# A change to a kernel

A Trainium2 kernel in Tile for eight cores. Each change is traced through the code before it is run; then its result is given, and at the end why.

## The inputs

From the reference program:

~~~python
kernel_name = 'mk_conv_seq_d1_conv_nchw128_1b53e5'
~~~

The reference program's inputs, by name, type and shape, before any split over the cores:

~~~text
x: bfloat16 [16, 128, 64, 64]
L0_conv_fc1_w: bfloat16 [256, 128]
L0_conv_fc1_b: bfloat16 [256]
L0_conv_dw_w: bfloat16 [256, 1, 3, 3]
L0_conv_dw_b: bfloat16 [256]
L0_conv_in_proj_w: bfloat16 [512, 256]
L0_conv_in_proj_b: bfloat16 [512]
L0_conv_x_proj_w: bfloat16 [2, 48, 256]
L0_conv_dt_proj_w: bfloat16 [2, 256, 16]
L0_conv_dt_proj_b: bfloat16 [2, 256]
L0_conv_A_log: bfloat16 [2, 256, 16]
L0_conv_Ds: bfloat16 [2, 256]
L0_conv_out_norm_w: bfloat16 [256]
L0_conv_out_norm_b: bfloat16 [256]
L0_conv_out_proj_w: bfloat16 [256, 256]
L0_conv_out_proj_b: bfloat16 [256]
L0_conv_norm_w: bfloat16 [256]
L0_conv_norm_b: bfloat16 [256]
L0_conv_fc2_w: bfloat16 [128, 256]
L0_conv_fc2_b: bfloat16 [128]
~~~

## The kernel

This version passes the check below.

~~~python
from contextlib import ExitStack
import concourse.bass as bass
import concourse.tile as tile
from concourse import mybir
from concourse.masks import make_identity
F32 = mybir.dt.float32
BF = mybir.dt.bfloat16
A = mybir.AluOpType
ACT = mybir.ActivationFunctionType
AX = mybir.AxisListType
TC = 128
NT = 32
NU = 16
CH = 512
GC = 16
NG = 128 // GC
def input_shard_spec():
    return {"x": (("core_a", "core_b", "hbm"), None, None, None)}
def kernel(tc, ins, outs):
    nc = tc.nc
    P = 128
    w = {k[len("L0_conv_"):]: v for k, v in ins.items() if k.startswith("L0_conv_")}
    x = ins["x"]
    out_v = outs[0].rearrange("(r b) c h w -> b c r (h w)", b=2)
    with ExitStack() as es:
        es.enter_context(nc.allow_non_contiguous_dma(reason="small parameter loads"))
        es.enter_context(nc.allow_low_precision(reason="bf16 activations"))
        pool = lambda name, bufs, space=None: es.enter_context(
            tc.tile_pool(name=name, bufs=bufs, **({"space": space} if space else {})))
        cst = pool("cst", 1)
        wk = pool("wk", 2)
        mn = pool("mn", 2)
        dr = pool("dr", 1, bass.MemoryType.DRAM)
        psA = pool("psA", 2, bass.MemoryType.PSUM)
        psY = pool("psY", 1, bass.MemoryType.PSUM)
        psF = pool("psF", 3, bass.MemoryType.PSUM)
        def ps():
            return psF.tile([P, CH], F32, name="psf")
        def big(name, shape=(P, 2, CH)):
            return wk.tile(list(shape), BF, name=name, tag="big", bufs=8)
        def small(name, shape=(P, CH)):
            return wk.tile(list(shape), BF, name=name, tag="small", bufs=4)
        uD = [dr.tile([8, P, TC], BF, name=f"uD{t}") for t in range(NT)]
        dtD = [dr.tile([8, P, TC], BF, name=f"dtD{t}") for t in range(NT)]
        bcD = [dr.tile([4, 2, 16, TC], BF, name=f"bcD{t}") for t in range(NT)]
        yD = [dr.tile([P, 8, TC], BF, name=f"yD{t}") for t in range(NU)]
        xiD = [dr.tile([P, 2, CH], BF, name=f"xiD{f}") for f in range(NU)]
        zD = [dr.tile([P, 2, CH], BF, name=f"zD{f}") for f in range(NU)]
        live = {}
        def a_load(f):
            xt = big("xt", (P, 2, 2, 256))
            rows = []
            for sl, lb in ((0, f), (1, NT - 1 - f)):
                r0, r1 = max(0, 2 * lb - 1), min(64, 2 * lb + 3)
                rows.append((r0 - (2 * lb - 1), r1 - r0))
                nc.sync.dma_start(out=xt[:, sl, :, 0:(r1 - r0) * 64],
                                  in_=x[:, :, r0:r1, :].rearrange("b c h w -> c b (h w)"))
            live["xt", f] = (xt, rows)
        s1 = small("s1", (P, 2, P))
        nc.scalar.dma_start(out=s1[:], in_=w["fc1_w"][:, :].rearrange("(h p) c -> p h c", p=P))
        a_load(0)
        ident = cst.tile([P, P], BF, name="ident")
        make_identity(nc, ident[:])
        vecs = [("dw_w", 18), ("fc1_b", 2), ("dw_b", 2), ("in_proj_b", 4), ("dt_proj_b", 4), ("out_norm_w", 2),
                ("out_norm_b", 2), ("out_proj_b", 2), ("norm_w", 2), ("norm_b", 2), ("fc2_b", 1), ("Ds", 4)]
        nv = sum(n for _, n in vecs)
        n1 = sum(n for _, n in vecs[:5])
        vb = cst.tile([P, nv], BF, name="vb")
        vf = cst.tile([P, nv], F32, name="vf")
        col = {}
        o = 0
        for name, n in vecs:
            col[name] = o
            o += n
        def load_vecs(part):
            for i, (name, n) in enumerate(part):
                o = col[name]
                if name == "dw_w":
                    nc.sync.dma_start(out=vb[:, o:o + n].rearrange("p (h t) -> p h t", h=2),
                                      in_=w["dw_w"][:, :, :, :].rearrange("(h p) o y x -> p h (o y x)", p=P))
                    continue
                src = w[name][:].rearrange("(h p) -> p h", p=P) if len(w[name].shape) == 1 else \
                    w[name][:, :].rearrange("k (h p) -> p (k h)", p=P)
                nc.sync.dma_start(out=vb[:, o:o + n], in_=src)
        load_vecs(vecs[:5])
        nc.vector.tensor_copy(vf[:, 0:n1], vb[:, 0:n1])
        def vec(name, i=0):
            return vf[:, col[name] + i:col[name] + i + 1]
        def transposed(dst, src_ap, rows, copy=nc.scalar.copy):
            p0 = ps()
            nc.tensor.matmul(p0[:, 0:rows], src_ap, ident[0:rows, 0:rows], start=True, stop=True)
            copy(dst, p0[:, 0:rows])
        stg = big("stg", (P, 4, 256))
        nc.sync.dma_start(out=stg[:], in_=w["in_proj_w"][:, :].rearrange("(h p) c -> p h c", p=P))
        s2 = small("s2", (48, 2, 256))
        nc.sync.dma_start(out=s2[:], in_=w["x_proj_w"][:, :, :].rearrange("k d c -> d k c"))
        s3 = small("s3", (P, 2, 2, 16))
        nc.sync.dma_start(out=s3[:], in_=w["dt_proj_w"][:, :, :].rearrange("k (h p) r -> p k h r", p=P))
        al = small("al", (P, P))
        for s in range(8):
            k, h = s // 4, s % 2
            nc.sync.dma_start(out=al[s * 16:(s + 1) * 16, :],
                              in_=w["A_log"][k, h * P:(h + 1) * P, :].rearrange("(c g) n -> c (g n)", g=8))
        pads = [cst.tile([P, 2, 2, 2, 4, 66], BF, name=f"pad{i}") for i in range(1)]
        for t in pads:
            nc.vector.memset(t[:], 0.0)
        fc1T = cst.tile([P, 256], BF, name="fc1T")
        for h in range(2):
            transposed(fc1T[:, h * P:(h + 1) * P], s1[:, h, :], P, nc.vector.tensor_copy)
        diag = cst.tile([P, 2, 9, P], BF, name="diag")
        for h in range(2):
            for t in range(9):
                i = col["dw_w"] + h * 9 + t
                nc.vector.tensor_scalar(diag[:, h, t, :], ident[:], vf[:, i:i + 1], None, A.mult)
        def a_fc1(f, sl):
            pad = pads[0]
            xt, rows = live["xt", f]
            d0, nr = rows[sl]
            for h in range(2):
                p0 = ps()
                pv = p0[:, 0:2 * nr * 64]
                nc.tensor.matmul(pv, fc1T[:, h * P:(h + 1) * P], xt[:, sl, :, 0:nr * 64], start=True, stop=True)
                if d0 > 0:
                    nc.vector.memset(pad[:, h, sl, :, 0:d0, :], 0.0)
                if d0 + nr < 4:
                    nc.vector.memset(pad[:, h, sl, :, d0 + nr:4, :], 0.0)
                if nr == 4:
                    nc.scalar.activation(pad[:, h, sl, :, :, 1:65].rearrange("p b r c -> p (b r) c"),
                                         pv.rearrange("p (r c) -> p r c", c=64), ACT.Identity, bias=vec("fc1_b", h))
                else:
                    for b in range(2):
                        nc.scalar.activation(pad[:, h, sl, b, d0:d0 + nr, 1:65],
                                             pv.rearrange("p (b r c) -> p b r c", b=2, c=64)[:, b],
                                             ACT.Identity, bias=vec("fc1_b", h))
        def a_conv(f):
            pad = pads[0]
            banks = live["conv", f] = []
            for h in range(2):
                p0 = ps()
                for t in range(9):
                    dy, dx = t // 3, t % 3
                    nc.tensor.matmul(p0[:], diag[:, h, t, :],
                                     pad[:, h, :, :, dy:dy + 2, dx:dx + 64].rearrange("p s b r c -> p (s b) r c"),
                                     start=t == 0, stop=t == 8)
                banks.append(p0)
        def a_silu(f):
            h2 = live["h2", f] = big("h2")
            for h, p0 in enumerate(live.pop(("conv", f))):
                nc.scalar.activation(h2[:, h, :], p0[:], ACT.Silu, bias=vec("dw_b", h))
        def b_in(f):
            h2 = live["h2", f]
            xi = live["xi", f] = big("xi")
            zz = big("zz")
            for o in range(4):
                p0 = ps()
                for ci in range(2):
                    nc.tensor.matmul(p0[:], inT[:, ci, o * P:(o + 1) * P], h2[:, ci, :], start=ci == 0, stop=ci == 1)
                nc.scalar.activation((xi if o < 2 else zz)[:, o % 2, :], p0[:], ACT.Silu, bias=vec("in_proj_b", o))
            nc.sync.dma_start(out=xiD[f][:], in_=xi[:])
            nc.sync.dma_start(out=zD[f][:], in_=zz[:])
        def rev(k, ap):
            return ap if k == 0 else ap[:, ::-1]
        def b_xp(f, k):
            xi = live["xi", f]
            p0 = ps()
            for ci in range(2):
                nc.tensor.matmul(p0[:], xpT[:, k, ci, :], rev(k, xi[:, ci, :]), start=ci == 0, stop=ci == 1)
            dbl = live["dbl", f, k] = small("dbl")
            nc.scalar.copy(dbl[:], p0[:])
            for sl, t in ((0, f), (1, NT - 1 - f)):
                nc.sync.dma_start(out=bcD[t][k * 2:k * 2 + 2].rearrange("b a n t -> (a n) b t"),
                                  in_=dbl[16:48, sl * 2 * TC:(sl + 1) * 2 * TC].rearrange("p (b t) -> p b t", b=2))
        def c_dt(f):
            xi = live["xi", f]
            du = wk.tile([P, 2, 2, 8, TC], BF, name="du", tag="huge", bufs=1)
            dt, ut = du[:, 0], du[:, 1]
            for k in range(2):
                dbl = live["dbl", f, k]
                for h in range(2):
                    p1 = ps()
                    nc.tensor.matmul(p1[:], dtT[:, k, h, :], dbl[:], start=True, stop=True)
                    sv = lambda t: t[:, :, k * 4:k * 4 + 4, :].rearrange("p s (b h) t -> p s b h t", h=2)[:, :, :, h, :]
                    nc.scalar.activation(sv(dt), p1[:].rearrange("p (s b t) -> p s b t", s=2, b=2), ACT.Softplus,
                                         bias=vec("dt_proj_b", k * 2 + h))
                    nc.vector.tensor_tensor(sv(ut), sv(dt), rev(k, xi[:, h, :]).rearrange("p (s b t) -> p s b t", s=2, b=2), A.mult)
            nc.sync.dma_start(out=dtD[f][:, :, :].rearrange("s c t -> c s t"), in_=dt[:, 0, :, :])
            live["du", f] = (dt, ut)
        def c_store(f):
            dt, ut = live.pop(("du", f))
            g = NT - 1 - f
            for dst, src in ((uD[f], ut[:, 0, :, :]), (dtD[g], dt[:, 1, :, :]), (uD[g], ut[:, 1, :, :])):
                nc.sync.dma_start(out=dst[:, :, :].rearrange("s c t -> c s t"), in_=src)
        a_fc1(0, 0)
        a_fc1(0, 1)
        a_conv(0)
        a_silu(0)
        inT = cst.tile([P, 2, 512], BF, name="inT", tag="inT")
        for o in range(4):
            for ci in range(2):
                transposed(inT[:, ci, o * P:(o + 1) * P], stg[:, o, ci * P:(ci + 1) * P], P,
                           nc.scalar.copy if ci else nc.vector.tensor_copy)
        b_in(0)
        xpT = cst.tile([P, 2, 2, P], BF, name="xpT")
        nc.gpsimd.memset(xpT[:], 0.0)
        for k in range(2):
            for ci in range(2):
                transposed(xpT[:, k, ci, 0:48], s2[:, k, ci * P:(ci + 1) * P], 48, nc.vector.tensor_copy)
        dtT = cst.tile([P, 2, 2, P], BF, name="dtT")
        nc.gpsimd.memset(dtT[:], 0.0)
        for k in range(2):
            for h in range(2):
                p0 = ps()
                nc.tensor.matmul(p0[0:16, 0:P], s3[:, k, h, :], ident[:], start=True, stop=True)
                nc.vector.tensor_copy(dtT[0:16, k, h, :], p0[0:16, 0:P])
        b_xp(0, 0)
        b_xp(0, 1)
        c_dt(0)
        c_store(0)
        an = wk.tile([P, 8, 16], BF, name="an", bufs=1)
        nc.scalar.activation(an[:].rearrange("p g n -> p (g n)"), al[:], ACT.Exp)
        wa = cst.tile([P, 8, 16, 8, 16], BF, name="wa")
        mask = mn.tile([P, 16, 8, 16], BF, name="mask", tag="ub", bufs=4)
        nc.vector.tensor_scalar(mask[:], ident[:].rearrange("p (s c) -> p c s", c=16).unsqueeze(3).broadcast_to([P, 16, 8, 16]),
                                -1.0, None, A.mult)
        for g in range(8):
            nc.vector.tensor_tensor(wa[:, g, :, :, :], mask[:],
                                    an[:, g, :].unsqueeze(1).unsqueeze(1).broadcast_to([P, 16, 8, 16]), A.mult)
        aT = [cst.tile([P, GC, TC + 1], F32, name=f"aT{i}") for i in range(3)]
        for t in aT:
            nc.gpsimd.memset(t[:, :, 0:1], 0.0)
        cX = [cst.tile([P, 8, TC], BF, name=f"cX{i}") for i in range(2)]
        for t in cX:
            nc.gpsimd.memset(t[:], 0.0)
        HB = [cst.tile([P, P * (TC + 1 + i)], BF, name=f"H{i}") for i in range(2)]
        H = [h[:, 0:P * (TC + 1)].rearrange("p (c t) -> p c t", c=P) for h in HB]
        HL = [HB[1][:, i * P * 65:(i + 1) * P * 65].rearrange("p (c t) -> p c t", c=P) for i in range(2)]
        chunk = {}
        def load_chunk(t):
            dtm = mn.tile([P, 8, TC], BF, name="dtm")
            nc.sync.dma_start(out=dtm[:], in_=dtD[t][:, :, :].rearrange("s (c g) t -> (s c) g t", g=8))
            bp = mn.tile([P, TC], BF, name="bp")
            for s in range(4):
                nc.sync.dma_start(out=bp[s * 32:s * 32 + 32, :],
                                  in_=bcD[t][s, 0, :, :].rearrange("n t -> (n t)").unsqueeze(0).broadcast_to([2, 16 * TC]))
            chunk[t] = (dtm, bp)
        def load_cx(t):
            for s in range(8):
                nc.sync.dma_start(out=cX[t % 2][s * 16:(s + 1) * 16, s, :], in_=bcD[t][s // 2, 1, :, :])
        ubs = {}
        def load_ub(i):
            t, g = divmod(i, NG)
            if t > NT:
                return
            t = min(t, NT - 1)
            ub = ubs[i] = mn.tile([P, GC, TC], BF, name="ub", bufs=4)
            nc.sync.dma_start(
                out=ub[:].rearrange("p c t -> p (c t)"),
                in_=uD[t][:, g * GC:(g + 1) * GC, :].rearrange("s c t -> s (c t)").unsqueeze(1).broadcast_to([8, 16, GC * TC]))
        def group(t, g):
            hc, hp = H[t % 2], H[(t + 1) % 2]
            dtm, bp = chunk[t]
            i = t * NG + g
            ub, at = ubs.pop(i), aT[i % 3]
            for hf in range(2):
                pa = psA.tile([P, 8, TC], F32, name="pa")
                for cg in range(8):
                    nc.tensor.matmul(pa[:, cg, :], wa[:, cg, 2 * g + hf, :, :].rearrange("p s n -> p (s n)"),
                                     dtm[:, cg, :], start=True, stop=True)
                nc.scalar.activation(at[:, hf * 8:hf * 8 + 8, 1:TC + 1], pa[:], ACT.Exp)
            bt = mn.tile([P, GC, TC + 1], BF, name="bt", bufs=3)
            if t == 0:
                nc.gpsimd.memset(bt[:, :, 0:1], 0.0)
            else:
                nc.scalar.copy(bt[:, :, 0:1], hp[:, g * GC:(g + 1) * GC, TC:TC + 1])
            (nc.vector if t == 0 and g < 2 else nc.gpsimd).tensor_tensor(bt[:, :, 1:TC + 1], ub[:], bp[:].unsqueeze(1).broadcast_to([P, GC, TC]), A.mult)
            nc.vector.tensor_tensor_scan(hc[:, g * GC:(g + 1) * GC, :].rearrange("p c t -> p (c t)"),
                                         at[:].rearrange("p c t -> p (c t)"), bt[:].rearrange("p c t -> p (c t)"),
                                         0.0, A.mult, A.add)
            load_ub(i + 3)
        def group_half(g, hf):
            t = NT - 1
            dtm, bp = chunk[t]
            i = (t + hf) * NG + g
            ub = ubs.pop(i)
            at = aT[i % 3][:].rearrange("p c t -> p (c t)")[:, 0:GC * 65]
            atv = at.rearrange("p (c t) -> p c t", c=GC)
            nc.gpsimd.memset(atv[:, :, 0:1], 0.0)
            pa = psA.tile([P, GC, 64], F32, name="pa")
            for c in range(GC):
                nc.tensor.matmul(pa[:, c, :], wa[:, c % 8, 2 * g + c // 8, :, :].rearrange("p s n -> p (s n)"),
                                 dtm[:, c % 8, hf * 64:hf * 64 + 64], start=True, stop=True)
            nc.scalar.activation(atv[:, :, 1:65], pa[:], ACT.Exp)
            bt = mn.tile([P, GC, TC + 1], BF, name="bt", bufs=3)
            bt = bt[:].rearrange("p c t -> p (c t)")[:, 0:GC * 65]
            btv = bt.rearrange("p (c t) -> p c t", c=GC)
            nc.scalar.copy(btv[:, :, 0:1], H[0][:, g * GC:(g + 1) * GC, TC:TC + 1] if hf == 0 else
                           HL[0][:, g * GC:(g + 1) * GC, 64:65])
            nc.gpsimd.tensor_tensor(btv[:, :, 1:65], ub[:, :, hf * 64:hf * 64 + 64],
                                    bp[:, hf * 64:hf * 64 + 64].unsqueeze(1).broadcast_to([P, GC, 64]), A.mult)
            nc.vector.tensor_tensor_scan(HL[hf][:, g * GC:(g + 1) * GC, :].rearrange("p c t -> p (c t)"), at, bt, 0.0, A.mult, A.add)
            load_ub(i + 3)
        yts = {}
        def contract(t, hf, i0, i1):
            if i0 == 0:
                yts["p"] = psY.tile([P, 64, 8], F32, name="yp")
            yp, cx = yts["p"], cX[t % 2]
            hc, o = (HL[hf], 1) if t == NT - 1 else (H[t % 2], 1 + hf * 64)
            for i in range(i0, i1):
                n = min(8, 64 - i)
                nc.tensor.matmul(yp[:, i:i + n, :], hc[:, :, o + i],
                                 cx[:, :, hf * 64 + i:hf * 64 + i + n].rearrange("p s t -> p t s"), start=True, stop=True)
        def evac(t, hf):
            if hf == 0:
                yts[t] = mn.tile([P, 8, TC], BF, name="yt", bufs=2)
            yt, yp = yts[t], yts["p"]
            nc.scalar.copy(yt[:, 0:4, hf * 64:hf * 64 + 64], yp[:, :, 0:4].rearrange("p t s -> p s t"))
            o = 64 - hf * 64
            nc.scalar.copy(yt[:, 4:8, o:o + 64][:, :, ::-1], yp[:, :, 4:8].rearrange("p t s -> p s t"))
            if hf == 1 and t < NU:
                nc.sync.dma_start(out=yD[t][:], in_=yt[:])
        ones = cst.tile([P, P], BF, name="ones")
        opbc = cst.tile([P, 2], F32, name="opbc")
        f2W = cst.tile([P, 2, P], BF, name="f2W")
        bfin = cst.tile([P, 1], F32, name="bfin")
        eps = cst.tile([P, 1], F32, name="eps")
        cd = cst.tile([P, P], BF, name="cd")
        co = cst.tile([P, P], BF, name="co")
        ld = cst.tile([P, 2, 2, P], BF, name="ld")
        def back_constants_0():
            load_vecs(vecs[5:])
        def back_constants_1():
            nc.vector.tensor_copy(vf[:, n1:], vb[:, n1:])
            nc.vector.memset(ones[:], 1.0 / 256)
            nc.vector.memset(co[:], -1.0 / 256)
            nc.vector.memset(eps[:], 1e-6)
            nc.vector.tensor_tensor(cd[:], ident[:], ones[:], A.subtract)
            dsum = wk.tile([P, 2], F32, name="dsum")
            ds = col["Ds"]
            nc.vector.tensor_tensor(dsum[:], vf[:, ds:ds + 2], vf[:, ds + 2:ds + 4], A.add)
            for ci in range(2):
                for o in range(2):
                    nc.vector.tensor_scalar(ld[:, ci, o, :], (cd if ci == o else co)[:], dsum[:, ci:ci + 1], None, A.mult)
        def back_constants_2():
            opWB = cst.tile([P, 2, 2, 256], BF, name="opWB", tag="inT")
            opW, opB = live["opWB"] = opWB[:, 0], opWB[:, 1]
            s4 = big("s4", (P, 2, 256))
            nc.sync.dma_start(out=s4[:], in_=w["out_proj_w"][:, :].rearrange("(h p) c -> p h c", p=P))
            for ci in range(2):
                p0 = ps()
                for o in range(2):
                    nc.tensor.matmul(p0[:, o * P:(o + 1) * P], s4[:, o, ci * P:(ci + 1) * P], ident[:], start=True, stop=True)
                mu = wk.tile([P, 1], F32, name="mu")
                nc.vector.tensor_reduce(mu[:], p0[:, 0:256], AX.X, A.add)
                nc.vector.tensor_scalar(mu[:], mu[:], 1.0 / 256, None, A.mult)
                nc.vector.tensor_scalar(opW[:, ci, :], p0[:, 0:256], mu[:], vec("out_norm_w", ci), A.subtract, A.mult)
                nc.vector.tensor_scalar(opB[:, ci, :], p0[:, 0:256], mu[:], vec("out_norm_b", ci), A.subtract, A.mult)
            p0 = ps()
            ob = col["out_proj_b"]
            for h in range(2):
                nc.tensor.matmul(p0[:, 0:1], ones[:], vb[:, ob + h:ob + h + 1], start=h == 0, stop=h == 1)
            mu = wk.tile([P, 1], F32, name="mu")
            nc.vector.tensor_copy(mu[:], p0[:, 0:1])
            nc.vector.tensor_scalar(opbc[:], vf[:, ob:ob + 2], mu[:], None, A.subtract)
            s5 = small("s5", (P, 256))
            nc.sync.dma_start(out=s5[:], in_=w["fc2_w"][:, :])
            f2T = live["f2T"] = small("f2T", (P, 2, P))
            for ci in range(2):
                p0 = ps()
                nc.tensor.matmul(p0[:, 0:P], s5[:, ci * P:(ci + 1) * P], ident[:], start=True, stop=True)
                nc.vector.tensor_copy(f2T[:, ci, :], p0[:, 0:P])
                nc.vector.tensor_scalar(f2W[:, ci, :], p0[:, 0:P], vec("norm_w", ci), None, A.mult)
        def back_constants_3():
            f2T = live["f2T"]
            p0 = ps()
            nb = col["norm_b"]
            for ci in range(2):
                nc.tensor.matmul(p0[:, 0:1], f2T[:, ci, :], vb[:, nb + ci:nb + ci + 1], start=ci == 0, stop=ci == 1)
            nc.vector.tensor_tensor(bfin[:], vec("fc2_b"), p0[:, 0:1], A.add)
        bk = {}
        def rstds(sqs):
            banks, rs = [], []
            for sq in sqs:
                p0 = ps()
                for h in range(2):
                    nc.tensor.matmul(p0[:], ones[:], sq[:, h, :], start=h == 0, stop=h == 1)
                banks.append(p0)
            for p0 in banks:
                nc.scalar.activation(p0[:], p0[:], ACT.Ln, bias=eps[:])
            for p0 in banks:
                r = small("rs")
                nc.scalar.activation(r[:], p0[:], ACT.Exp, scale=-0.5)
                rs.append(r[:].unsqueeze(1).broadcast_to([P, 2, CH]))
            return rs
        def back_load(t):
            f = NT - 1 - t
            yo, xi, zz = big("yo", (P, 8, TC)), big("xi2"), big("zz2")
            nc.sync.dma_start(out=yo[:], in_=yD[f][:])
            nc.sync.dma_start(out=xi[:], in_=xiD[f][:])
            nc.sync.dma_start(out=zz[:], in_=zD[f][:])
            xr = small("xr")
            for sl, lb in ((0, f), (1, t)):
                nc.sync.dma_start(out=xr[:].rearrange("p (s b t) -> p s b t", s=2, b=2)[:, sl],
                                  in_=x[:, :, 2 * lb:2 * lb + 2, :].rearrange("b c h w -> c b (h w)"))
            bk[t] = dict(yo=yo, xi=xi, zz=zz, xr=xr)
        def back_centre(t):
            d = bk[t]
            yt, yo, xi = yts.pop(t), d["yo"], d["xi"]
            sq = d["sq"] = big("sq")
            yc = d["yc"] = big("yc")
            for o in range(2):
                p0 = ps()
                for sl in range(2):
                    n = 0
                    pv = p0[:, sl * 256:sl * 256 + 256]
                    y0, y1 = (yo, yt) if sl == 0 else (yt, yo)
                    for ci in range(2):
                        cw = (cd if ci == o else co)[:]
                        k0 = y0[:, 0:4, :].rearrange("p (b h) t -> p b h t", h=2)[:, :, ci, :]
                        k1 = y1[:, 4:8, :].rearrange("p (b h) t -> p b h t", h=2)[:, ::-1, ci, :]
                        for wt, src in ((cw, k0), (cw, k1), (ld[:, ci, o, :], xi[:, ci, sl * 256:sl * 256 + 256])):
                            nc.tensor.matmul(pv, wt, src, start=n == 0, stop=n == 5)
                            n += 1
                nc.scalar.activation(sq[:, o, :], p0[:], ACT.Square)
                nc.scalar.copy(yc[:, o, :], p0[:])
        def back_norms(t, u):
            d, e = bk.get(t), bk.get(u)
            rs = rstds(([d["sq"]] if d else []) + ([e["sq2"]] if e else []))
            if e:
                nc.vector.tensor_tensor(e["vv"][:], e["vv"][:], rs[-1], A.mult)
            if d:
                yc, zz = d["yc"], d["zz"]
                nc.vector.tensor_tensor(yc[:], yc[:], rs[0], A.mult)
                nc.vector.tensor_tensor(yc[:], yc[:], zz[:], A.mult)
        def back_out(t):
            d = bk[t]
            yc, zz = d["yc"], d["zz"]
            opW, opB = live["opWB"]
            vv = d["vv"] = big("vv")
            sq2 = d["sq2"] = big("sq2")
            for o in range(2):
                p0 = ps()
                for i, (wt, src) in enumerate(((opB, zz), (opW, yc))):
                    for ci in range(2):
                        nc.tensor.matmul(p0[:], wt[:, ci, o * P:(o + 1) * P], src[:, ci, :], start=i + ci == 0, stop=i + ci == 2)
                nc.scalar.activation(sq2[:, o, :], p0[:], ACT.Square, bias=opbc[:, o:o + 1])
                nc.scalar.activation(vv[:, o, :], p0[:], ACT.Identity, bias=opbc[:, o:o + 1])
        def back_fin(t):
            d = bk.pop(t)
            f = NT - 1 - t
            p0 = ps()
            nc.tensor.matmul(p0[:], ident[:], d["xr"][:], start=True, stop=False)
            for ci in range(2):
                nc.tensor.matmul(p0[:], f2W[:, ci, :], d["vv"][:, ci, :], start=False, stop=ci == 1)
            last = t >= NT - 2
            for hf in range(2 if last else 1):
                n = 256 if last else CH
                lo = hf * n
                mine = small("mine", (P, n))
                nc.scalar.activation(mine[:], p0[:, lo:lo + n], ACT.Identity, bias=bfin[:])
                every = mn.tile([P, 8, n], BF, name="every", tag="ub", bufs=4) if last else \
                    wk.tile([P, 8, n], BF, name="every", tag="huge", bufs=1)
                with tc.collective(replica_groups=[list(range(8))], shared_outs=[every[:]], sems=1) as cc:
                    (recv,) = cc.sems
                    cc.remote_dma_broadcast_einops(every[:], mine[:], remote_sem=recv, repeat="R p f -> S p R f")
                    cc.wait_inc(recv, 16, acquire=[every[:]])
                for sl, lb in ((0, f), (1, t)):
                    for b in range(2):
                        o = (sl * 2 + b) * TC - lo
                        if 0 <= o < n:
                            nc.sync.dma_start(out=out_v[b, :, :, lb * TC:(lb + 1) * TC], in_=every[:, :, o:o + TC])
        def ln_warm():
            r = wk.tile([P, 1], F32, name="warm", bufs=1)
            nc.scalar.activation(r[:], eps[:], ACT.Ln)
        plan = {}
        def at(t, g, fn, *args):
            plan.setdefault((t, g), []).append((fn, args))
        for t, g, fn, *args in (
                (0, 0, a_silu, 1), (0, 0, b_in, 1), (0, 0, a_load, 3), (0, 1, b_xp, 1, 0), (0, 2, b_xp, 1, 1),
                (0, 2, a_fc1, 2, 0), (0, 3, a_fc1, 2, 1), (0, 4, a_conv, 2), (0, 3, c_dt, 1), (0, 3, load_chunk, 1), (0, 4, c_store, 1), (0, 5, a_silu, 2),
                (0, 5, a_fc1, 3, 0), (0, 6, a_fc1, 3, 1), (0, 7, a_conv, 3)):
            at(t, g, fn, *args)
        for t in range(1, NU):
            if t + 2 < NU:
                at(t, 0, a_silu, t + 2)
            if t + 1 < NU:
                at(t, 0, b_in, t + 1)
                at(t, 1, b_xp, t + 1, 0)
                at(t, 2, b_xp, t + 1, 1)
                at(t, 3, c_dt, t + 1)
                at(t, 3, load_chunk, t + 1)
                at(t, 4, c_store, t + 1)
            if t + 3 < NU:
                at(t, 1, a_load, t + 3)
                at(t, 4, a_fc1, t + 3, 0)
                at(t, 5, a_fc1, t + 3, 1)
                at(t, 7, a_conv, t + 3)
        for t in range(NT):
            if NU <= t + 1 < NT:
                at(t, 5, load_chunk, t + 1)
            at(t, 4, load_cx, t)
            if t < NT - 2:
                for g in range(8):
                    hf, j = divmod(g, 4)
                    if j < 3:
                        at(t + 1, g, contract, t, hf, (0, 22, 43)[j], (22, 43, 64)[j])
                    else:
                        at(t + 1, g, evac, t, hf)
            if NU <= t < NT - 2:
                at(t + 1, 6, back_load, t)
                at(t + 2, 0, back_centre, t)
                at(t + 2, 1, back_norms, t, t - 1)
                at(t + 2, 6 - (t == NT - 3), back_out, t)
                at(t + 3, 6, back_fin, t) if t < NT - 3 else None
        T1, T2, T3 = NT - 1, NT - 2, NT - 3
        for t, g, fn, *args in (
                (T1, 0, contract, T2, 0, 0, 32), (T1, 1, contract, T2, 0, 32, 64), (T1, 2, evac, T2, 0),
                (T1, 2, contract, T2, 1, 0, 32), (T1, 2, back_load, T2), (T1, 3, contract, T2, 1, 32, 64), (T1, 4, evac, T2, 1),
                (T1, 5, back_centre, T2), (T1, 6, back_norms, T2, T3), (T1, 7, contract, T1, 0, 0, 64), (T1, 7, back_load, T1),
                (NT, 0, evac, T1, 0), (NT, 0, back_fin, T3), (NT, 0, ln_warm), (NT, 0, contract, T1, 1, 0, 64), (NT, 0, evac, T1, 1),
                (NT, 0, back_out, T2), (NT, 1, back_centre, T1), (NT, 1, back_norms, T1, T2), (NT, 1, ln_warm),
                (NT, 1, back_fin, T2), (NT, 1, back_out, T1), (NT, 2, back_norms, NT, T1), (NT, 2, back_fin, T1)):
            at(t, g, fn, *args)
        at(12, 3, back_constants_0)
        at(14, 3, back_constants_1)
        at(15, 3, back_constants_2)
        at(16, 3, back_constants_3)
        a_load(1)
        a_fc1(1, 0)
        a_fc1(1, 1)
        a_load(2)
        a_conv(1)
        load_chunk(0)
        load_ub(0)
        load_ub(1)
        load_ub(2)
        E = mybir.EngineType
        with tc.manual_schedule(engines={E.PE, E.Activation, E.DVE, E.Pool}):
            for t in range(NT + 1):
                for g in range(NG):
                    if t < NT - 1:
                        group(t, g)
                    elif t == NT - 1:
                        for k in (2 * g, 2 * g + 1):
                            group_half(k % 8, k // 8)
                    for fn, args in plan.get((t, g), ()):
                        fn(*args)
~~~

## The check

Each version is built for the chip and then run in the instruction-level simulator with its race detector on. The run must end, and the outputs must be finite and agree with the reference within bounds. A version can fail by a data race, a semaphore race, a deadlock, NaN or inf, wrong values, a read of memory that it has not written, or a refusal by the build. The simulator fills memory that was never written with NaN and refuses most reads of bytes that still belong to an earlier tile. Tile gives a tile its slot at its first write; tiles of one tag take their slots in the order in which the code first writes them, while other ready work may be reordered; a deadlock over slots is found when the kernel is built.

## Change 1, to the kernel above

~~~diff
--- before.py
+++ after.py
@@ -106,7 +106,7 @@
             nc.vector.memset(t[:], 0.0)
         fc1T = cst.tile([P, 256], BF, name="fc1T")
         for h in range(2):
-            transposed(fc1T[:, h * P:(h + 1) * P], s1[:, h, :], P, nc.vector.tensor_copy)
+            transposed(fc1T[:, h * P:(h + 1) * P], s1[:, h, :], P)
         diag = cst.tile([P, 2, 9, P], BF, name="diag")
         for h in range(2):
             for t in range(9):
@@ -192,26 +192,27 @@
                 nc.sync.dma_start(out=dst[:, :, :].rearrange("s c t -> c s t"), in_=src)
         a_fc1(0, 0)
         a_fc1(0, 1)
+        inT = cst.tile([P, 2, 512], BF, name="inT", tag="inT")
+        xpT = cst.tile([P, 2, 2, P], BF, name="xpT")
+        nc.gpsimd.memset(xpT[:], 0.0)
+        dtT = cst.tile([P, 2, 2, P], BF, name="dtT")
+        nc.gpsimd.memset(dtT[:], 0.0)
+        pt = psA.tile([P, 8, TC], F32, name="pa")
+        for o in range(4):
+            for ci in range(2):
+                nc.tensor.matmul(pt[:, ci * 4 + o, :], stg[:, o, ci * P:(ci + 1) * P], ident[:], start=True, stop=True)
+        nc.scalar.copy(inT[:, 0, :], pt[:, 0:4, :].rearrange("p o c -> p (o c)"))
+        nc.vector.tensor_copy(inT[:, 1, :], pt[:, 4:8, :].rearrange("p o c -> p (o c)"))
+        pt = psA.tile([P, 8, TC], F32, name="pa")
+        for k in range(2):
+            for i in range(2):
+                nc.tensor.matmul(pt[:, k * 2 + i, 0:48], s2[:, k, i * P:(i + 1) * P], ident[0:48, 0:48], start=True, stop=True)
+                nc.tensor.matmul(pt[0:16, 4 + k * 2 + i, :], s3[:, k, i, :], ident[:], start=True, stop=True)
+        nc.vector.tensor_copy(xpT[:].rearrange("p k c n -> p (k c) n")[:, :, 0:48], pt[:, 0:4, 0:48])
+        nc.vector.tensor_copy(dtT[0:16].rearrange("p k c n -> p (k c) n"), pt[0:16, 4:8, :])
         a_conv(0)
         a_silu(0)
-        inT = cst.tile([P, 2, 512], BF, name="inT", tag="inT")
-        for o in range(4):
-            for ci in range(2):
-                transposed(inT[:, ci, o * P:(o + 1) * P], stg[:, o, ci * P:(ci + 1) * P], P,
-                           nc.scalar.copy if ci else nc.vector.tensor_copy)
         b_in(0)
-        xpT = cst.tile([P, 2, 2, P], BF, name="xpT")
-        nc.gpsimd.memset(xpT[:], 0.0)
-        for k in range(2):
-            for ci in range(2):
-                transposed(xpT[:, k, ci, 0:48], s2[:, k, ci * P:(ci + 1) * P], 48, nc.vector.tensor_copy)
-        dtT = cst.tile([P, 2, 2, P], BF, name="dtT")
-        nc.gpsimd.memset(dtT[:], 0.0)
-        for k in range(2):
-            for h in range(2):
-                p0 = ps()
-                nc.tensor.matmul(p0[0:16, 0:P], s3[:, k, h, :], ident[:], start=True, stop=True)
-                nc.vector.tensor_copy(dtT[0:16, k, h, :], p0[0:16, 0:P])
         b_xp(0, 0)
         b_xp(0, 1)
         c_dt(0)
@@ -402,24 +403,32 @@
                 nc.sync.dma_start(out=xr[:].rearrange("p (s b t) -> p s b t", s=2, b=2)[:, sl],
                                   in_=x[:, :, 2 * lb:2 * lb + 2, :].rearrange("b c h w -> c b (h w)"))
             bk[t] = dict(yo=yo, xi=xi, zz=zz, xr=xr)
-        def back_centre(t):
+        def back_centre(t, part=None):
             d = bk[t]
-            yt, yo, xi = yts.pop(t), d["yo"], d["xi"]
+            yo, xi = d["yo"], d["xi"]
+            yt = yts.pop(t) if part != 0 else None
+            if part != 1:
+                d["pc"] = [psA.tile([P, CH], F32, name="pa") for _ in range(2)] if part == 0 else [ps(), ps()]
+                for o in range(2):
+                    p0 = d["pc"][o]
+                    for ci in range(2):
+                        nc.tensor.matmul(p0[:], ld[:, ci, o, :], xi[:, ci, :], start=ci == 0, stop=False)
+                    for sl in range(2):
+                        for ci in range(2):
+                            old = yo[:, 0:4, :].rearrange("p (b h) t -> p b h t", h=2)[:, :, ci, :] if sl == 0 else \
+                                yo[:, 4:8, :].rearrange("p (b h) t -> p b h t", h=2)[:, ::-1, ci, :]
+                            nc.tensor.matmul(p0[:, sl * 256:sl * 256 + 256], (cd if ci == o else co)[:], old, start=False, stop=False)
+            if part == 0:
+                return
             sq = d["sq"] = big("sq")
             yc = d["yc"] = big("yc")
             for o in range(2):
-                p0 = ps()
+                p0 = d["pc"][o]
                 for sl in range(2):
-                    n = 0
-                    pv = p0[:, sl * 256:sl * 256 + 256]
-                    y0, y1 = (yo, yt) if sl == 0 else (yt, yo)
                     for ci in range(2):
-                        cw = (cd if ci == o else co)[:]
-                        k0 = y0[:, 0:4, :].rearrange("p (b h) t -> p b h t", h=2)[:, :, ci, :]
-                        k1 = y1[:, 4:8, :].rearrange("p (b h) t -> p b h t", h=2)[:, ::-1, ci, :]
-                        for wt, src in ((cw, k0), (cw, k1), (ld[:, ci, o, :], xi[:, ci, sl * 256:sl * 256 + 256])):
-                            nc.tensor.matmul(pv, wt, src, start=n == 0, stop=n == 5)
-                            n += 1
+                        new = yt[:, 4:8, :].rearrange("p (b h) t -> p b h t", h=2)[:, ::-1, ci, :] if sl == 0 else \
+                            yt[:, 0:4, :].rearrange("p (b h) t -> p b h t", h=2)[:, :, ci, :]
+                        nc.tensor.matmul(p0[:, sl * 256:sl * 256 + 256], (cd if ci == o else co)[:], new, start=False, stop=sl + ci == 2)
                 nc.scalar.activation(sq[:, o, :], p0[:], ACT.Square)
                 nc.scalar.copy(yc[:, o, :], p0[:])
         def back_norms(t, u):
@@ -475,9 +484,9 @@
         def at(t, g, fn, *args):
             plan.setdefault((t, g), []).append((fn, args))
         for t, g, fn, *args in (
-                (0, 0, a_silu, 1), (0, 0, b_in, 1), (0, 0, a_load, 3), (0, 1, b_xp, 1, 0), (0, 2, b_xp, 1, 1),
-                (0, 2, a_fc1, 2, 0), (0, 3, a_fc1, 2, 1), (0, 4, a_conv, 2), (0, 3, c_dt, 1), (0, 3, load_chunk, 1), (0, 4, c_store, 1), (0, 5, a_silu, 2),
-                (0, 5, a_fc1, 3, 0), (0, 6, a_fc1, 3, 1), (0, 7, a_conv, 3)):
+                (0, 0, a_load, 3), (0, 2, a_silu, 1), (0, 2, b_in, 1), (0, 2, a_fc1, 2, 0), (0, 3, a_fc1, 2, 1), (0, 3, b_xp, 1, 0),
+                (0, 3, b_xp, 1, 1), (0, 4, c_dt, 1), (0, 4, load_chunk, 1), (0, 4, c_store, 1), (0, 4, a_conv, 2),
+                (0, 6, a_silu, 2), (0, 6, a_fc1, 3, 0), (0, 6, a_fc1, 3, 1), (0, 7, a_conv, 3)):
             at(t, g, fn, *args)
         for t in range(1, NU):
             if t + 2 < NU:
@@ -516,9 +525,10 @@
                 (T1, 0, contract, T2, 0, 0, 32), (T1, 1, contract, T2, 0, 32, 64), (T1, 2, evac, T2, 0),
                 (T1, 2, contract, T2, 1, 0, 32), (T1, 2, back_load, T2), (T1, 3, contract, T2, 1, 32, 64), (T1, 4, evac, T2, 1),
                 (T1, 5, back_centre, T2), (T1, 6, back_norms, T2, T3), (T1, 7, contract, T1, 0, 0, 64), (T1, 7, back_load, T1),
-                (NT, 0, evac, T1, 0), (NT, 0, back_fin, T3), (NT, 0, ln_warm), (NT, 0, contract, T1, 1, 0, 64), (NT, 0, evac, T1, 1),
-                (NT, 0, back_out, T2), (NT, 1, back_centre, T1), (NT, 1, back_norms, T1, T2), (NT, 1, ln_warm),
-                (NT, 1, back_fin, T2), (NT, 1, back_out, T1), (NT, 2, back_norms, NT, T1), (NT, 2, back_fin, T1)):
+                (NT, 0, back_fin, T3), (NT, 0, evac, T1, 0), (NT, 0, back_out, T2), (NT, 0, back_centre, T1, 0),
+                (NT, 0, back_norms, None, T2), (NT, 0, ln_warm), (NT, 0, contract, T1, 1, 0, 64), (NT, 0, evac, T1, 1),
+                (NT, 1, back_centre, T1, 1), (NT, 1, back_fin, T2), (NT, 1, back_norms, T1, None), (NT, 1, ln_warm),
+                (NT, 1, back_out, T1), (NT, 2, back_norms, None, T1), (NT, 2, back_fin, T1)):
             at(t, g, fn, *args)
         at(12, 3, back_constants_0)
         at(14, 3, back_constants_1)
~~~

### Trace

1. Hunks, in order.
 - Hunk 1: the two `fc1T` copies move from Vector to Scalar (default `copy=nc.scalar.copy`).
 - Hunk 2: `inT`, `xpT`, `dtT` are built before `a_conv(0)`, through two `psA` tiles named "pa" instead of sixteen `psf` tiles, with four wide copies.
 - Hunk 3: `back_centre(t, part=None)` takes two banks at once, issues `ld` over 512 columns, then the `yo` terms, then the `yt` terms. Part 0 uses `psA` tiles and stops before the `yt` terms; part 1 finishes.
 - Hunk 4: in the t=0 plan `a_load(3)` goes first; `a_silu(1)`/`b_in(1)` move to (0,2), both `b_xp(1,·)` to (0,3), `c_dt(1)`/`load_chunk(1)` to (0,4), `a_silu(2)` and `a_fc1(3,0)` to (0,6).
 - Hunk 5: the tail is reordered; `back_norms` gets `None` arguments.

2. Hunk 1. ScalarE may read PSUM and write SBUF bf16. `fc1T` is then read by `a_fc1` matmuls, and Tile orders that dependency. Closed.

3. Hunk 2, PSUM space. `psA.tile([P, 8, TC], F32, name="pa")` is 8·128·4 = 4096 B, two banks. Could `pt` become a tag of its own? Lists such as `aT{i}` in the one-buffer pool `cst` coexist under distinct `name`s, so the name sets the tag. "pa" keeps 2 slots × 2 banks = 4, with 1 for `psY` and 3 for `psF`: 8 banks. Space is unchanged.

4. Hunk 2, contents of the first `pt`. The matmul writes index `ci * 4 + o`, lhsT `stg[:, o, ci*P:...]`, rhs `ident`. Trip ci=0,o=0 writes slot 0; ci=1,o=0 slot 4; ci=1,o=3 slot 7. Bank 0 holds slots 0–3 and bank 1 slots 4–7. `inT[:, 0, :]` receives slots 0–3, column o·128+c, which equals the former `inT[:, ci, o*P:(o+1)*P]`. Each matmul has `start=True`; the Trainium skill's PSUM page says this clears bits over the bank, not data, so four independent products in one bank survive. Scalar reads bank 0 and Vector bank 1, so those two do not collide.

5. Second `pt`. Bank 0: slots k·2+i, columns 0:48, lhsT `s2[:, k, i*P:...]` on 48 partitions against `ident[0:48, 0:48]`: output [128,48]. Bank 1: slots 4..7, partitions 0:16, lhsT [128,16]: output [16,128]. The copies read `pt[:, 0:4, 0:48]` and `pt[0:16, 4:8, :]`, exactly the written bytes; columns 48:128 and partitions 16: are not read. The Pool memsets of `xpT` and `dtT` are written earlier in code on the same tiles, so Tile orders them before the Vector copies. No unwritten read here.

6. Pools around hunk 2. `a_conv(0)` now holds two `psf` banks and is followed at once by `a_silu(0)`, then `b_in(0)`. Nothing asks for banks in between. `small`: s1, s2, s3 and al fill four slots; `dbl` 0,0 and 0,1 need two freed. s1 is freed by `fc1T`, s2 and s3 by the second `pt`, all earlier. Closed. The third "pa" tile, in `group(0,0)`, needs the first `pt`, which is freed by the `inT` copies.

7. Hunk 4, `psf` and pad. `a_conv(1)` before the loop holds two banks until `a_silu(1)` at (0,2). Does anything at (0,0) or (0,1) need a third and fourth? `group` uses only `psA`; (0,0) has just `a_load(3)`; (0,1) is empty. At (0,2) the silu precedes `b_in` and `a_fc1(2,0)`. `a_conv(2)` comes after `c_dt(1)` within (0,4), holds two banks over an empty (0,5), and is drained by the first call at (0,6). `a_conv(3)` at (0,7) is drained by `a_silu(3)` at (1,0). The single pad is rewritten by `a_fc1(2,0)` after `a_conv(1)`, and by `a_fc1(3,0)` after `a_conv(2)`. No cycle.

8. Hunk 4, `big` (8 slots). Order of first writes: xt0, stg, h2_0, xi_0, zz_0, xt1, xt2, xt3: eight. h2_1 needs xt0 (done after `a_fc1(0,1)`), xi_1 needs stg, zz_1 needs h2_0; all are freed before the loop. h2_2 at (0,6) can use xi_0, freed by `c_dt(0)`. Then h2_3, xi_2, zz_2 use zz_0, xt1, xt2, the last freed by `a_fc1(2,1)` at (0,3). xt4 at (1,1) uses xt3, freed at (0,6). Closed.

9. Hunk 4, DRAM order. Is any `uD[1]`, `dtD[1]` or `bcD[1]` read traced before its write? `bcD[1]` is written by `b_xp(1,·)` at (0,3); `dtD[1]` by `c_dt(1)`, listed before `load_chunk(1)` at (0,4); `uD[1]` by `c_store(1)` at (0,4). The first `uD[1]` read is `load_ub(8)`, called at the end of `group(0,5)` (i=5, i+3=8). One group of margin remains, so it reads written bytes. `du` in "huge" waits for `c_store(0)`, earlier.

10. Hunk 3, terms. Old sl=0: k0 from yo[0:4], k1 from yt[4:8] reversed; sl=1: k0 from yt[0:4], k1 from yo[4:8] reversed. New `old` is yo[0:4] for sl=0 and yo[4:8] reversed for sl=1; `new` is the complement. `ld` with `xi[:, ci, :]` covers both halves in one pass of 512 columns, one bank. Twelve half-width terms per bank become two full and eight half: the same sum.

11. Hunk 3, bits. The first matmul, ci=0, `start=True`, writes all 512 columns and sets their bits; all later ones have start False and add. The former code cleared twice per bank; now once. `stop=sl + ci == 2` is set only on the last, over columns 256:512; could the read of columns 0:256 see an unfinished group? The PSUM page says `last_mm` has no observable effect. It is the last matmul in the bank, and Tile orders the read after the writes. Whether the builder wants a stop over every column is not shown; the page gives no such rule of the hardware.

12. Split call. Part 0 runs at (NT,0), after all `group_half` calls at (31,0..7), so both "pa" slots come free when their Exps finish and nobody wants them later. `d["pc"]` holds one bank in each slot. Matmuls between the parts (`rstds`, `contract(T1,1)`) go to `psF` and `psY`, other banks, so no `start` there can clear the open groups' bits. Part 0 reads yo, xi from `back_load(T1)` at (31,7), and yD[0], xiD[0] were stored long before. `yts.pop` happens only in part 1, after `evac(T1,1)`; `evac(T1,0)` wrote the other halves. Each is written first.

13. Part None. Two `ps()` of three; at t≥16 no conv bank is held, and `rstds` takes at most two after the Square/copy reads. Fits.

14. Hunk 5, names. `back_norms(None, T2)`: `bk.get(None)` is None, so only `sq2` of T2, written by `back_out(T2)` just before; `rs[-1]` exists. `back_norms(T1, None)` uses `rs[0]` with `sq` from part 1. `back_norms(None, T1)` follows `back_out(T1)`. `back_fin(T2)` follows its norms. Order 29, 30, 31 of collectives is kept on all cores.

15. Tail slots. `small`: after `back_load(T1)` xr29, xr30, xr31, then mine29 makes four; xr29 goes with its matmul. Then rs for T2: xr30, xr31, mine29, rs: four. `back_fin(T2)`: xr30, xr31, two mines, once rs and mine29 are gone; rs31 follows once xr30 is free. `big`: at `back_out(T2)` zz30, yc30, yo31, xi31, zz31 plus vv30, sq2_30: seven. Part 1 adds sq, yc to yo31, xi31, zz31, vv30: six. Both pools progress. `psY`: `evac(T1,0)` precedes the second `contract` that takes the one slot.

16. Weighing. No fault was found. The riskiest new access is the accumulation left open in the "pa" banks across part 0 and part 1; it is closed by `start=ci == 0` over all 512 columns and by the absence of any `psA` user after `group_half`. Residual doubt lies in the half-width stop flag. The forecast is a pass.

Verdict before the run: it passes the check (chance of passing: 86 in 100).

### Result

The version passed the check.

## Why change 1 passed

A near version produced NaN or inf:

~~~text
concourse.bass_interp.WorkerFailure: Worker process crashed during simulation: 1 (exit code 1), 2 (exit code 1), 3 (exit code 1), 4 (exit code 1), 5 (exit code 1), 6 (exit code 1), 7 (exit code 1), 8 (exit code 1)
Worker 1 raised bass_rust.NonfiniteError: uD1_115 has 262144 nan elements, 100%
(The other workers' errors are in this exception's `raised`, and on stderr.)
~~~

From that version to this one:

~~~diff
--- before.py
+++ after.py
@@ -411,11 +411,12 @@
                 d["pc"] = [psA.tile([P, CH], F32, name="pa") for _ in range(2)] if part == 0 else [ps(), ps()]
                 for o in range(2):
+                    p0 = d["pc"][o]
+                    for ci in range(2):
+                        nc.tensor.matmul(p0[:], ld[:, ci, o, :], xi[:, ci, :], start=ci == 0, stop=False)
                     for sl in range(2):
-                        pv = d["pc"][o][:, sl * 256:sl * 256 + 256]
                         for ci in range(2):
                             old = yo[:, 0:4, :].rearrange("p (b h) t -> p b h t", h=2)[:, :, ci, :] if sl == 0 else \
                                 yo[:, 4:8, :].rearrange("p (b h) t -> p b h t", h=2)[:, ::-1, ci, :]
-                            nc.tensor.matmul(pv, (cd if ci == o else co)[:], old, start=ci == 0, stop=False)
-                            nc.tensor.matmul(pv, ld[:, ci, o, :], xi[:, ci, sl * 256:sl * 256 + 256], start=False, stop=False)
+                            nc.tensor.matmul(p0[:, sl * 256:sl * 256 + 256], (cd if ci == o else co)[:], old, start=False, stop=False)
             if part == 0:
                 return
@@ -428,5 +429,5 @@
                         new = yt[:, 4:8, :].rearrange("p (b h) t -> p b h t", h=2)[:, ::-1, ci, :] if sl == 0 else \
                             yt[:, 0:4, :].rearrange("p (b h) t -> p b h t", h=2)[:, :, ci, :]
-                        nc.tensor.matmul(p0[:, sl * 256:sl * 256 + 256], (cd if ci == o else co)[:], new, start=False, stop=ci == 1)
+                        nc.tensor.matmul(p0[:, sl * 256:sl * 256 + 256], (cd if ci == o else co)[:], new, start=False, stop=sl + ci == 2)
                 nc.scalar.activation(sq[:, o, :], p0[:], ACT.Square)
                 nc.scalar.copy(yc[:, o, :], p0[:])
@@ -485,5 +486,5 @@
         for t, g, fn, *args in (
                 (0, 0, a_load, 3), (0, 2, a_silu, 1), (0, 2, b_in, 1), (0, 2, a_fc1, 2, 0), (0, 3, a_fc1, 2, 1), (0, 3, b_xp, 1, 0),
-                (0, 3, b_xp, 1, 1), (0, 4, c_dt, 1), (0, 4, load_chunk, 1), (0, 4, a_conv, 2), (0, 5, c_store, 1),
+                (0, 3, b_xp, 1, 1), (0, 4, c_dt, 1), (0, 4, load_chunk, 1), (0, 4, c_store, 1), (0, 4, a_conv, 2),
                 (0, 6, a_silu, 2), (0, 6, a_fc1, 3, 0), (0, 6, a_fc1, 3, 1), (0, 7, a_conv, 3)):
             at(t, g, fn, *args)
~~~

The change moves frame 1's planned calls from `a_silu(1)` to `load_chunk(1)` later and leaves `c_store(1)` at (0,4); the near version moved that call too, so the tightest place is the first read of `uD[1]`. In `group(0,5)`, i=5, and its closing `load_ub(i + 3)` is `load_ub(8)`. `divmod(8, 8)` gives t=1, g=0, a read of `uD[1]`. Inside one (t, g) step the loop calls `group(t, g)` first and the `plan` functions after it. The passing line `(0, 4, c_store, 1)` comes after `(0, 4, c_dt, 1)`, so the write precedes that read by one step.

The near version had `(0, 5, c_store, 1)`, which runs after `load_ub(8)` has been issued. Tile's dependency follows the order in the code, so the read came before any write of that buffer.

The message fits: it names uD1 with 262144 NaN, 100%. `load_ub` reads `uD[t]` through `broadcast_to([8, 16, GC * TC])`, that is 8·16·2048 = 262144 elements, while the buffer itself holds 8·128·128 = 131072. Only `load_ub` reads `uD`, so the read is this broadcast load. The deciding rule, that a DRAM buffer must be written earlier in the code than it is read, comes from the code and the message.

The trace in hindsight. The forecast was right. Step 9 decided it: it found `load_ub(8)` at the end of `group(0,5)` and the store at (0,4), "One group of margin"; the near version spent exactly that margin. Recounted, one count is too high: step 15 still counts yo31 and xi31 in part 1, though only part 0 reads them, so four `big` tiles are in use there, not six; its conclusion stands. Step 3 rested on an inference that the `name` sets the tag; the build's acceptance agrees with it. Step 11 left open whether the builder wants a stop over every column; the pass shows that this builder and simulator accept the half-width stop. The hardware side rests on the PSUM page's statement that `last_mm` has no observable effect, not on the run.

To carry over. When a schedule table moves a producer to a later step, find the earliest prefetch of its DRAM buffer, here `load_ub(i + 3)`, and check whether that step issues the prefetch before or after its planned functions.
